# A change to a kernel

A Trainium2 kernel in raw Bass. Each change is traced through the code before it is run; then its result is given, and at the end why.

## The inputs

The reference program's inputs, by name, type and shape:

~~~text
x: float32 [32, 512, 640]
ctx_2048: float32 [32, 77, 1024]
L0_xattn_to_q_w: float32 [640, 640]
L0_xattn_to_k_w: float32 [1024, 640]
L0_xattn_to_v_w: float32 [1024, 640]
L0_xattn_to_k_object_w: float32 [1024, 640]
L0_xattn_to_v_object_w: float32 [1024, 640]
L0_xattn_to_k_others_w: float32 [1024, 640]
L0_xattn_to_v_others_w: float32 [1024, 640]
L0_xattn_to_k_ip_w: float32 [1024, 640]
L0_xattn_to_v_ip_w: float32 [1024, 640]
L0_xattn_to_out_w: float32 [640, 640]
L0_xattn_to_out_b: float32 [640]
~~~

## The kernel

This version passes the check below. Parts that the changes do not touch are left out, as marked.

~~~python
import concourse.bass as bass
from concourse import mybir
from contextlib import ExitStack
F32, F32R = mybir.dt.float32, mybir.dt.float32r
ALU = mybir.AluOpType
ACT = mybir.ActivationFunctionType
AX = mybir.AxisListType
B, S, C = 32, 512, 640
N_TXT, CA = 77, 1024
HD = 32
P = 128
CC = C // P
KC = CA // P
QT = S // P
HG = P // HD
GK = HG * N_TXT
SQ = 32
KB = -(-N_TXT // SQ)
ROW = (HG - 1) * N_TXT + KB * SQ + 1
CQ = C // (P // SQ)
SCALE = HD ** -0.5
TOK = B * N_TXT
HALF = C // 2
DMA = 16
TB = 256
BLOCKS = -(-TOK // TB)
LAST = TOK - (BLOCKS - 1) * TB
HEAD = 2
PAIRS = (BLOCKS - 1 - HEAD) // 2
TAIL = range(HEAD + 2 * PAIRS, BLOCKS)
WSLOTS = 8
CSLOTS = 4
CTILES = TB // P
def orders(*steps):
    return [[(word[0], int(word[1:] or 0)) for word in step.split()] for step in steps]
TENSOR = orders("S0 S1 S2 S3 V Q0 Q1 Q2 Q3 Q4 P7",
                "S0 S1 S2 S3 V Q0 Q1 Q2 Q3 Q4 O0 O1",
                "S0 S1 S2 S3 V Q0 Q1 Q2 Q3 Q4 O2",
                "S0 S1 S2 S3 V Q0 Q1 Q2 Q3 Q4 O3 O4",
                "S0 S1 S2 S3 V O5 Q0 Q1 Q2 Q3 Q4 O6")
SCALAR = orders("S0 S1 V S2 S3 Q",
                "S0 S1 V S2 S3 Q",
                "S0 S1 V S2 S3 Q",
                "S0 S1 V S2 S3 Q X0 X1 X2 X3 X4",
                "S0 S1 V S2 S3 Q")
VECTOR = orders("M0 M1 M2 M3 R0 R1 T0 V R2 T1 R3 T2 Q T3 P7",
                "M0 M1 M2 M3 R0 R1 T0 V R2 T1 R3 T2 Q T3 Y0 O0 Y1 O1",
                "M0 M1 M2 M3 R0 R1 T0 V R2 T1 R3 T2 Q T3 Y2 Y3 O2",
                "M0 M1 M2 M3 R0 R1 T0 V Y4 R2 T1 R3 T2 Q T3 X0 O3 X1 X2 O4",
                "M0 M1 M2 M3 X3 X4 R0 R1 T0 V R2 T1 O5 R3 T2 T3 Q O6")
POOL = orders("N0 N1 N2 N3 C2 C3",
              "N0 N1 N2 N3",
              "N0 N1 N2 N3",
              "N0 N1 N2 N3",
              "N0 N1 N2 N3 B0 B1")
HALVES = 2 * QT
CREDIT = 16
def tokens_of(j):
    return LAST if isinstance(j, int) and j == BLOCKS - 1 else TB
# ... lines 60 to 65 left out
    for j in TAIL:
        body(j, j % 2)
def cross_attention(nc, x, ctx, wq, wk, wv, wo, bias, out):
    k_scratch = nc.dram_tensor("k_scratch", (2, C, TOK), F32, kind="Internal").ap()
    v_scratch = nc.dram_tensor("v_scratch", (TOK, C), F32, kind="Internal").ap()
    p_scratch = nc.dram_tensor("p_scratch", (2, KB, P, HG * P), F32, kind="Internal").ap()
    with ExitStack() as stack:
        def sbuf(name, shape, dtype=F32):
            return stack.enter_context(nc.sbuf_tensor(name, shape, dtype))
        kept = {
            "ident": sbuf("ident", [P, P]),
            "x_raw": sbuf("x_raw", [P, 2, S // SQ, CQ]),
            "wq": sbuf("wq_split", [P, 2, CC, C], F32R),
            "wo": sbuf("wo_split", [P, 2, CC, C], F32R),
        }
        x_loaded = stack.enter_context(nc.semaphore("x_loaded"))
        x_v = x.rearrange("b (n q) (i c) -> b i q n c", q=SQ, i=P // SQ)
        x_rows = x.rearrange("b (t p) c -> b p t c", p=P)
        project_context(nc, ctx, wq, wk, wv, wo, kept, k_scratch, v_scratch, x_v, x_loaded)
        attend(nc, x_v, x_rows, bias, out, kept, k_scratch, v_scratch, p_scratch, x_loaded)
def project_context(nc, ctx, wq, wk, wv, wo, kept, k_scratch, v_scratch, x_v, x_loaded):
    with ExitStack() as stack:
        def sbuf(name, shape, dtype=F32):
            return stack.enter_context(nc.sbuf_tensor(name, shape, dtype))
        def sem(name):
            return stack.enter_context(nc.semaphore(name))
# ... lines 92 to 94 left out
        wv_s = sbuf("wv_split", [P, 2, KC, C], F32R)
        ctx_raw = sbuf("ctx_raw", [P, CSLOTS, CA])
        ctx_t = [sbuf(f"ctx_t{i}", [P, 2, KC, TB], F32R) for i in range(2)]
        k_out = sbuf("k_out", [P, 2, 2, TB])
        v_out = sbuf("v_out", [P, 2, HALF])
        bank = [stack.enter_context(nc.psum_tensor(f"p1_bank{i}", [P, 512], F32)) for i in range(6)]
        t_bank, k_bank, v_bank = bank[0:2], bank[2:4], bank[4:6]
        id_zero, id_ready = sem("id_zero"), sem("id_ready")
        w_loaded = [sem(f"w_loaded{i}") for i in range(WSLOTS)]
        w_high, w_split = sem("w_high"), sem("w_split")
        c_loaded = [sem(f"c_loaded{i}") for i in range(CSLOTS)]
        t_done, t_high, t_split = sem("t_done"), sem("t_high"), sem("t_split")
        k_done, k_high, k_split = sem("k_done"), sem("k_high"), sem("k_split")
        v_done, v_copied = sem("v_done"), sem("v_copied")
        k_stored = [sem(f"k_stored{i}") for i in range(2)]
        v_stored = [sem(f"v_stored{i}") for i in range(2)]
        chunks = ([(wk, wk_s, k) for k in range(KC)] + [(wv, wv_s, k) for k in range(KC)]
                  + [(wq, kept["wq"], k) for k in range(CC)] + [(wo, kept["wo"], k) for k in range(CC)])
        WK_CHUNKS, WKV_CHUNKS = KC, 2 * KC
        def loads_by(n):
            return sum(P // SQ if chunks[i][0] is wq else 1 for i in range(n % WSLOTS, n + 1, WSLOTS))
        def splits_at(j, m):
            if not isinstance(j, int) or j >= HEAD:
                return range(0)
            n0, n1 = [(WK_CHUNKS, WKV_CHUNKS), (WKV_CHUNKS, len(chunks))][j]
            each = -(-(n1 - n0) // CC)
            return range(n0 + m * each, min(n0 + (m + 1) * each, n1))
        TU = KC // 2
        VU = CTILES * 2
        def tiles_of(tokens):
            return [(t0, min(P, tokens - t0)) for t0 in range(0, tokens, P)]
        def v_units(tokens):
            return [(t0, rows, hf) for t0, rows in tiles_of(tokens) for hf in range(2)]
        block = stack.enter_context(nc.Block())
        @block.sync
        def _(sp):
            def load_block(j, parity):
                for i, (t0, rows) in enumerate(tiles_of(tokens_of(j))):
                    slot = parity * CTILES + i
                    if not isinstance(j, int) or j >= 2:
                        sp.wait_ge(t_done, TU * (j - 1))
                    sp.dma_start(ctx_raw[0:rows, slot, :], ctx[bass.ds(j * TB + t0, rows), :])\
                      .then_inc(c_loaded[slot], DMA)
            load_block(0, 0)
            for n, (dram, _, k) in enumerate(chunks):
                if n >= WSLOTS:
                    sp.wait_ge(w_split, n - WSLOTS + 1)
                if dram is wq:
                    for i in range(P // SQ):
                        r = i * CQ + k * SQ
                        sp.dma_start(stage[i * SQ:(i + 1) * SQ, n % WSLOTS, :], dram[r:r + SQ, :])\
                          .then_inc(w_loaded[n % WSLOTS], DMA)
                else:
                    sp.dma_start(stage[:, n % WSLOTS, :], dram[k * P:(k + 1) * P, :])\
                      .then_inc(w_loaded[n % WSLOTS], DMA)
                if n == KC - 1:
                    load_block(1, 1)
                if n == 2 * KC + 1:
                    load_block(2, 0)
            load_block(3, 1)
            sp.wait_ge(w_split, len(chunks))
            for i in range(P // SQ):
                sp.dma_start(kept["x_raw"][i * SQ:(i + 1) * SQ, 0, :, :], x_v[0][i]).then_inc(x_loaded, DMA)
            with sp.Fori(0, PAIRS - 1) as i:
                for half in range(2):
                    load_block(2 * i + (4 + half), half)
            for j in TAIL:
                load_block(j, j % 2)
        @block.gpsimd
        def _(pool):
            nc.gpsimd.memset(ident[:, :], 0.0).then_inc(id_zero, 1)
            pool.wait_ge(id_zero, 1)
            nc.gpsimd.affine_select(out=ident[:, :], in_=ident[:, :], compare_op=ALU.not_equal, fill=1.0,
                                    base=0, pattern=[[-1, P]], channel_multiplier=1).then_inc(id_ready, 1)
            def store(j, parity):
                tokens = tokens_of(j)
                for m in range(CC):
                    slot = (parity * CC + m) % 2
                    pool.wait_ge(k_split, CC * j + m + 1)
                    pool.dma_start(k_scratch[:, m * P:(m + 1) * P, bass.ds(j * TB, tokens)].rearrange("s p t -> p s t"),
                                   k_out[:, slot, :, 0:tokens]).then_inc(k_stored[slot], DMA)
                for u, (t0, rows, hf) in enumerate(v_units(tokens)):
                    pool.wait_ge(v_copied, VU * j + u + 1)
                    pool.dma_start(v_scratch[bass.ds(j * TB + t0, rows), hf * HALF:(hf + 1) * HALF],
                                   v_out[0:rows, u % 2, :]).then_inc(v_stored[u % 2], DMA)
            blocks(pool, store)
            for i in range(2):
                pool.wait_ge(k_stored[i], DMA * (CC * BLOCKS // 2))
                pool.wait_ge(v_stored[i], DMA * (VU * BLOCKS // 2))
        @block.scalar
        def _(act):
            def split_weights(which):
                for n in which:
                    _, dst, k = chunks[n]
                    act.wait_ge(w_loaded[n % WSLOTS], DMA * loads_by(n))
                    nc.scalar.activation(dst[:, 0, k, :], stage[:, n % WSLOTS, :], ACT.Copy).then_inc(w_high, 1)
            def context_high(j, parity, u):
                tokens = tokens_of(j)
                if not isinstance(j, int) or j >= 2:
                    act.wait_ge(v_done, VU * (j - 1))
                act.wait_ge(t_done, TU * j + u + 1)
                nc.scalar.activation(ctx_t[parity][:, 0, 2 * u:2 * u + 2, 0:tokens],
                                     t_bank[u % 2][:, 0:2 * tokens].rearrange("p (k t) -> p k t", k=2),
                                     ACT.Copy).then_inc(t_high, 1)
            def keys_high(j, parity, m):
                slot, tokens = (parity * CC + m) % 2, tokens_of(j)
                act.wait_ge(k_done, CC * j + m + 1)
                if not (isinstance(j, int) and CC * j + m < 2):
                    act.wait_ge(k_stored[slot], DMA // 2 * (CC * j + m - slot))
                nc.scalar.activation(k_out[:, slot, 0, 0:tokens].bitcast(F32R), k_bank[slot][:, 0:tokens],
                                     ACT.Copy, scale=SCALE).then_inc(k_high, 1)
            def values(j):
                for u, (_, rows, _) in enumerate(v_units(tokens_of(j))):
                    act.wait_ge(v_done, VU * j + u + 1)
                    if not (isinstance(j, int) and j == 0 and u < 2):
                        act.wait_ge(v_stored[u % 2], DMA * (VU // 2 * j + u // 2))
                    nc.scalar.activation(v_out[0:rows, u % 2, :], v_bank[u % 2][0:rows, 0:HALF],
                                         ACT.Copy).then_inc(v_copied, 1)
            for u in range(TU):
                context_high(0, 0, u)
            split_weights(range(WK_CHUNKS))
            def body(j, parity):
                for m in range(CC):
                    keys_high(j, parity, m)
                    if m < TU and not (isinstance(j, int) and j == BLOCKS - 1):
                        context_high(j + 1, 1 - parity, m)
                    split_weights(splits_at(j, m))
                values(j)
            blocks(act, body)
        @block.vector
        def _(dve):
            def split_weights(which):
                for n in which:
                    _, dst, k = chunks[n]
                    dve.wait_ge(w_high, n + 1)
                    nc.vector.tensor_tensor(dst[:, 1, k, :], stage[:, n % WSLOTS, :], dst[:, 0, k, :].bitcast(F32),
                                            ALU.subtract).then_inc(w_split, 1)
            def context_low(j, parity, u):
                tokens = tokens_of(j)
                dve.wait_ge(t_high, TU * j + u + 1)
                nc.vector.tensor_tensor(ctx_t[parity][:, 1, 2 * u:2 * u + 2, 0:tokens],
                                        t_bank[u % 2][:, 0:2 * tokens].rearrange("p (k t) -> p k t", k=2),
                                        ctx_t[parity][:, 0, 2 * u:2 * u + 2, 0:tokens].bitcast(F32),
                                        ALU.subtract).then_inc(t_split, 1)
            def keys_low(j, parity, m):
                slot, tokens = (parity * CC + m) % 2, tokens_of(j)
                dve.wait_ge(k_high, CC * j + m + 1)
                nc.vector.scalar_tensor_tensor(out=k_out[:, slot, 1, 0:tokens], in0=k_bank[slot][:, 0:tokens],
                                               scalar=SCALE, in1=k_out[:, slot, 0, 0:tokens], op0=ALU.mult,
                                               op1=ALU.subtract).then_inc(k_split, 1)
            for u in range(TU):
                context_low(0, 0, u)
            split_weights(range(WK_CHUNKS))
            def body(j, parity):
                for m in range(CC):
                    keys_low(j, parity, m)
                    if m < TU and not (isinstance(j, int) and j == BLOCKS - 1):
                        context_low(j + 1, 1 - parity, m)
                    split_weights(splits_at(j, m))
            blocks(dve, body)
        @block.tensor
        def _(pe):
            def transposes(j, parity, u):
                tokens = tokens_of(j)
                if not isinstance(j, int) or TU * j + u >= 2:
                    pe.wait_ge(t_split, TU * j + u - 1)
                for i, (t0, rows) in enumerate(tiles_of(tokens)):
                    slot = parity * CTILES + i
                    if u == 0:
                        pe.wait_ge(c_loaded[slot], DMA // 2 * (j - parity) + DMA)
                    for k in range(2):
                        last = nc.tensor.transpose(t_bank[u % 2][:, k * tokens + t0:k * tokens + t0 + rows],
                                                   ctx_raw[0:rows, slot, (2 * u + k) * P:(2 * u + k + 1) * P],
                                                   ident[0:rows, 0:rows])
                last.then_inc(t_done, 1)
            def keys(j, parity, m):
                slot, tokens = (parity * CC + m) % 2, tokens_of(j)
                if not (isinstance(j, int) and CC * j + m < 2):
                    pe.wait_ge(k_split, CC * j + m - 1)
                n = 0
                for k in range(KC):
                    if m == 0 and isinstance(j, int) and j == 0:
                        pe.wait_ge(w_split, k + 1)
                    if m == 0 and k % 2 == 0:
                        pe.wait_ge(t_split, TU * j + k // 2 + 1)
                    for a, b in ((0, 0), (1, 0), (0, 1)):
                        last = nc.tensor.matmul(k_bank[slot][:, 0:tokens], wk_s[:, a, k, m * P:(m + 1) * P],
                                                ctx_t[parity][:, b, k, 0:tokens], start=n == 0, stop=n == 3 * KC - 1)
                        n += 1
                last.then_inc(k_done, 1)
            def values(j, parity):
                if isinstance(j, int) and j == 0:
                    pe.wait_ge(w_split, WKV_CHUNKS)
                for u, (t0, rows, hf) in enumerate(v_units(tokens_of(j))):
                    if not (isinstance(j, int) and j == 0 and u < 2):
                        pe.wait_ge(v_copied, VU * j + u - 1)
                    n = 0
                    for k in range(KC):
                        for a, b in ((0, 0), (1, 0), (0, 1)):
                            last = nc.tensor.matmul(v_bank[u % 2][0:rows, 0:HALF], ctx_t[parity][:, a, k, t0:t0 + rows],
                                                    wv_s[:, b, k, hf * HALF:(hf + 1) * HALF], start=n == 0,
                                                    stop=n == 3 * KC - 1)
                            n += 1
                    last.then_inc(v_done, 1)
            pe.wait_ge(id_ready, 1)
            for u in range(TU):
                transposes(0, 0, u)
            def body(j, parity):
                for m in range(CC):
                    keys(j, parity, m)
                    if m < TU and not (isinstance(j, int) and j == BLOCKS - 1):
                        transposes(j + 1, 1 - parity, m)
                values(j, parity)
            blocks(pe, body)
def attend(nc, x_v, x_rows, bias, out, kept, k_scratch, v_scratch, p_scratch, x_loaded):
    with ExitStack() as stack:
        def sbuf(name, shape, dtype=F32):
            return stack.enter_context(nc.sbuf_tensor(name, shape, dtype))
        def sem(name):
            return stack.enter_context(nc.semaphore(name))
# ... lines 315 to 317 left out
        x_turned = x_raw[:, 1, :, :].rearrange("p n c -> p (n c)").rearrange("p (c s) -> p c s", s=S)
        x_bias = sbuf("x_bias", [P, 2, QT, C])
        x_t = sbuf("x_t", [P, 2, CC, S], F32R)
        q_t = [sbuf(f"q_t{i}", [P, 2, S], F32R) for i in range(2)]
        k_diag = sbuf("k_diag", [P, 2, CC, GK], F32R)
        v_sb = sbuf("v_sb", [N_TXT, CC, P])
        probs = sbuf("probs", [P, QT, ROW])
        turned = [sbuf(f"turned{i}", [P, KB, HG, QT, SQ]) for i in range(2)]
        probs_t = sbuf("probs_t", [N_TXT, P // SQ, HG, P])
        negmax = sbuf("negmax", [P, 2, QT, HG])
        sums = sbuf("sums", [P, 2, QT, HG])
        rsum = sbuf("rsum", [P, 2, QT, HG])
        o_t = [sbuf(f"o_t{i}", [P, 2, CC, S], F32R) for i in range(2)]
        bank = [stack.enter_context(nc.psum_tensor(f"p2_bank{i}", [P, 512], F32)) for i in range(8)]
        s_bank, q_bank, pv_bank, fill_bank = bank[0:4], bank[4], bank[5], bank[6:8]
        bias_loaded, diag_zero = sem("bias_loaded"), sem("diag_zero")
        k_loaded = [sem(f"k_loaded{i}") for i in range(CC)]
        v_loaded = [sem(f"v_loaded{i}") for i in range(CC)]
        s_done, max_ready, exp_done = sem("s_done"), sem("max_ready"), sem("exp_done")
        rsum_ready, probs_ready = sem("rsum_ready"), sem("probs_ready")
        probs_zero, probs_turned, pv_done = sem("probs_zero"), sem("probs_turned"), sem("pv_done")
        probs_written = [sem(f"probs_written{i}") for i in range(2)]
        probs_read = [sem(f"probs_read{i}") for i in range(2)]
        q_done, q_high, q_ready = sem("q_done"), sem("q_high"), sem("q_ready")
        ot_high, ot_ready = sem("ot_high"), sem("ot_ready")
        xt_turned, xt_high, xt_ready = sem("xt_turned"), sem("xt_high"), sem("xt_ready")
        out_done, out_added = sem("out_done"), sem("out_added")
# ... lines 345 to 348 left out
        def heads_of(t):
            return probs[:, t, 0:GK].rearrange("p (h k) -> p h k", k=N_TXT)
        def tiles_of(columns):
            return columns.rearrange("p (t i q) -> p t i q", t=QT, q=SQ)
        def rows_of(columns):
            return columns.rearrange("p (i t q) -> p t i q", t=QT, q=SQ)
        def squares_of(t):
            whole = probs[:, t, :]
            return bass.AP(whole.tensor, whole.offset, [whole.ap[0], [N_TXT, HG], [SQ, KB], [1, SQ]])
        TILES = CC * QT
# ... lines 359 to 366 left out
        def steps(order, b, parity, age, last):
            for g in range(CC):
                for kind, k in order[g]:
                    left_out = (kind in "OC" and age == 0 or kind == "P" and age < 2 or kind in "XY" and last
                                or kind == "V" and age == 0 and g < 2
                                or kind == "Q" and last and g == CC - 1)
                    if not left_out:
                        yield g, (parity + g) % 2, kind, k
        def before(b, g):
            return (b, g - 2) if g > 1 else (b - 1, CC - 2 + g)
        def after(b, g):
            return (b, g + 1) if g < CC - 1 else (b + 1, 0)
        block = stack.enter_context(nc.Block())
        @block.sync
        def _(sp):
            def load_x(b):
                sp.wait_ge(xt_turned, CC * b)
                for i in range(P // SQ):
                    sp.dma_start(x_blocks[i * SQ:(i + 1) * SQ, :, :], x_v[b][i]).then_inc(x_loaded, DMA)
            def load_x_bias(b, parity):
                sp.wait_ge(out_stored[parity], DMA * QT // 2 * (b - parity) + CREDIT)
                sp.dma_start(x_bias[:, parity, :, :], x_rows[b]).then_inc(x_bias_loaded[parity], DMA)
            def load_k(b, g):
                for h in range(HG):
                    r = g * P + h * HD
                    sp.dma_start(k_diag[h * HD:(h + 1) * HD, :, g, h * N_TXT:(h + 1) * N_TXT].bitcast(F32),
                                 k_scratch[:, r:r + HD, bass.ds(b * N_TXT, N_TXT)].rearrange("s p t -> p s t"))\
                      .then_inc(k_loaded[g], DMA)
            def load_v(b, g):
                sp.dma_start(v_sb[:, g, :], v_scratch[bass.ds(b * N_TXT, N_TXT), g * P:(g + 1) * P])\
                  .then_inc(v_loaded[g], DMA)
            def store_out(b, parity, t):
                sp.wait_ge(out_added, HALVES * b + 2 * t + 2 + CREDIT)
                sp.dma_start(out_v[b][t], x_bias[:, parity, t, :]).then_inc(out_stored[parity], DMA)
# ... lines 401 to 412 left out
            sp.dma_start(bias_all[:, :], bias.rearrange("(a n) -> a n", a=1).broadcast_to([P, C]))\
              .then_inc(bias_loaded, DMA)
            load_x(1)
            for g in range(CC):
                sp.wait_ge(diag_zero, g + 1)
                load_k(0, g)
                load_v(0, g)
            def body(b, parity, age, last):
                for g in range(CC):
                    n, slot = CC * b + g, (parity + g) % 2
                    if not (age == 0 and g < 2):
                        sp.wait_ge(pv_done, n - 1)
                        if g < 2:
                            load_v(b, g + CC - 2)
                        elif not last:
                            load_v(b + 1, g - 2)
                    if not (age == 0 and g == 0):
                        read_probs(n - 1, 1 - slot)
                    for kind, k in TENSOR[(g - 1) % CC]:
                        if kind == "O" and k % 2 == 1 and g > 0 and age > 0:
                            store_out(b - 1, 1 - parity, k // 2)
                        if kind == "O" and k % 2 == 1 and g == 0 and age > 1 or kind == "P" and age > 1:
                            store_out(b - 2, parity, k // 2)
                    if not last:
                        sp.wait_ge(s_done, TILES * b + QT * (g + 1))
                        load_k(b + 1, g)
                    if g == 2:
                        load_x_bias(b, parity)
                    if g == 4 and not (isinstance(b, int) and b + 2 >= B):
                        load_x(b + 2)
                    write_probs(n, slot)
# ... lines 444 to 450 left out
            for i in range(2):
                sp.wait_ge(out_stored[i], DMA * QT * B // 2 + CREDIT)
        @block.gpsimd
        def _(pool):
            for g in range(CC):
                nc.gpsimd.memset(k_diag[:, :, g, :].bitcast(F32), 0.0).then_inc(diag_zero, 1)
            nc.gpsimd.memset(probs[:, :, GK:ROW], 0.0).then_inc(probs_zero, 1)
            pool.sem_inc(out_stored[0], CREDIT)
            pool.sem_inc(out_stored[1], CREDIT)
            pool.wait_ge(bias_loaded, DMA)
            def add_bias(b, parity, t):
                pool.wait_ge(x_bias_loaded[parity], DMA // 2 * (b - parity) + DMA)
                nc.gpsimd.tensor_tensor(x_bias[:, parity, t, :], x_bias[:, parity, t, :], bias_all[:, :],
                                        ALU.add).then_inc(x_bias_ready, 1)
            def normalise(b, g, slot, t):
                pool.wait_ge(rsum_ready, TILES * b + QT * g + t + 1)
                nc.gpsimd.tensor_tensor(heads_of(t), heads_of(t),
                                        rsum[:, slot, t, :].unsqueeze(2).to_broadcast([P, HG, N_TXT]),
                                        ALU.mult).then_inc(probs_ready, 1)
            def body(b, parity, age, last):
                for g, slot, kind, k in steps(POOL, b, parity, age, last):
                    if kind == "N":
                        normalise(b, g, slot, k)
                    elif kind == "B":
                        add_bias(b, parity, k)
                    elif kind == "C":
                        add_bias(b - 1, 1 - parity, k)
            batches(pool, body)
            for t in (2, 3):
                add_bias(B - 1, (B - 1) % 2, t)
        @block.scalar
        def _(act):
            def exps(b, g, slot, t):
                act.wait_ge(max_ready, TILES * b + QT * g + t + 1)
                if not (isinstance(b, int) and CC * b + g == 0):
                    act.wait_ge(probs_turned, TILES * b + QT * (g - 1) + t + 1)
                for h in range(HG):
                    last = nc.scalar.activation(heads_of(t)[:, h, :], s_bank[t][:, h * N_TXT:(h + 1) * N_TXT],
                                                ACT.Exp, bias=negmax[:, slot, t, h:h + 1],
                                                accum_out=sums[:, slot, t, h:h + 1])
                last.then_inc(exp_done, 1)
            def q_high_part(n, slot):
                act.wait_ge(q_done, n + 1)
                nc.scalar.activation(tiles_of(q_t[slot][:, 0, :]), rows_of(q_bank[:, :]), ACT.Copy).then_inc(q_high, 1)
            def ot_high_part(b, g, parity):
                act.wait_ge(pv_done, CC * b + g + 1)
                nc.scalar.activation(o_t[parity][:, 0, g, :], pv_bank[:, :], ACT.Copy).then_inc(ot_high, 1)
            def xt_high_part(b, c):
                act.wait_ge(xt_turned, CC * b + c + 1)
                if not (isinstance(b, int) and b == 0):
                    act.wait_ge(q_done, CC * b)
                nc.scalar.activation(x_t[:, 0, c, :], x_turned[:, c, :], ACT.Copy).then_inc(xt_high, 1)
            for c in range(CC):
                xt_high_part(0, c)
            q_high_part(0, 0)
            def body(b, parity, age, last):
                for g, slot, kind, k in steps(SCALAR, b, parity, age, last):
                    if kind == "S":
                        exps(b, g, slot, k)
                    elif kind == "Q":
                        q_high_part(CC * b + g + 1, 1 - slot)
                    elif kind == "V":
                        ot_high_part(*before(b, g), parity if g > 1 else 1 - parity)
                    elif kind == "X":
                        xt_high_part(b + 1, k)
            batches(act, body)
            for g in (CC - 2, CC - 1):
                ot_high_part(B - 1, g, (B - 1) % 2)
        @block.vector
        def _(dve):
            def maxima(b, g, slot, t):
                dve.wait_ge(s_done, TILES * b + QT * g + t + 1)
                nc.vector.tensor_reduce(negmax[:, slot, t, :],
                                        s_bank[t][:, 0:GK].rearrange("p (h k) -> p h k", k=N_TXT),
                                        AX.X, ALU.max, negate=True).then_inc(max_ready, 1)
            def reciprocals(b, g, slot, t):
                dve.wait_ge(exp_done, TILES * b + QT * g + t + 1)
                nc.vector.reciprocal(rsum[:, slot, t, :], sums[:, slot, t, :]).then_inc(rsum_ready, 1)
            def turn_probs(b, g, slot, t):
                n = CC * b + g
                if isinstance(n, int) and n == 0 and t == 0:
                    dve.wait_ge(probs_zero, 1)
                dve.wait_ge(probs_ready, TILES * b + QT * g + t + 1)
                if t == 0 and not (isinstance(n, int) and n < 2):
                    dve.wait_ge(probs_written[slot], DMA // 2 * (n - slot))
                nc.vector.transpose(turned[slot][:, :, :, t, :].rearrange("p k h q -> p h k q"),
                                    squares_of(t)).then_inc(probs_turned, 1)
            def q_low_part(n, slot):
                dve.wait_ge(q_high, n + 1)
                nc.vector.tensor_tensor(tiles_of(q_t[slot][:, 1, :]), rows_of(q_bank[:, :]),
                                        tiles_of(q_t[slot][:, 0, :].bitcast(F32)), ALU.subtract).then_inc(q_ready, 1)
            def ot_low_part(b, g, parity):
                dve.wait_ge(ot_high, CC * b + g + 1)
                nc.vector.tensor_tensor(o_t[parity][:, 1, g, :], pv_bank[:, :], o_t[parity][:, 0, g, :].bitcast(F32),
                                        ALU.subtract).then_inc(ot_ready, 1)
            def turn_x(b, c):
                if c == 0:
                    dve.wait_ge(x_loaded, DMA * (P // SQ) * (b + 1))
                nc.vector.transpose(x_turned[:, c, :].rearrange("p (n q) -> p n q", q=SQ),
                                    x_blocks[:, :, c * SQ:(c + 1) * SQ]).then_inc(xt_turned, 1)
            def xt_low_part(b, c):
                dve.wait_ge(xt_high, CC * b + c + 1)
                nc.vector.tensor_tensor(x_t[:, 1, c, :], x_turned[:, c, :], x_t[:, 0, c, :].bitcast(F32),
                                        ALU.subtract).then_inc(xt_ready, 1)
# ... lines 555 to 562 left out
                turn_x(0, c)
            for c in range(CC):
                xt_low_part(0, c)
            q_low_part(0, 0)
            def body(b, parity, age, last):
                for g, slot, kind, k in steps(VECTOR, b, parity, age, last):
                    if kind == "M":
                        maxima(b, g, slot, k)
                    elif kind == "R":
                        reciprocals(b, g, slot, k)
                    elif kind == "T":
                        turn_probs(b, g, slot, k)
                    elif kind == "Q":
                        q_low_part(CC * b + g + 1, 1 - slot)
                    elif kind == "V":
                        ot_low_part(*before(b, g), parity if g > 1 else 1 - parity)
                    elif kind == "X":
                        xt_low_part(b + 1, k)
                    elif kind == "Y":
                        turn_x(b + 1, k)
                    elif kind == "O":
                        add_output(b - 1, k, 1 - parity, fill_bank[k % 2])
                    elif kind == "P":
                        add_output(b - 2, k, parity, fill_bank[k % 2])
# ... lines 587 to 593 left out
        def _(pe):
            PASSES = ((0, 0), (1, 0), (0, 1))
            def project_q(b, g, c):
                if g == 0:
                    pe.wait_ge(xt_ready, CC * b + c + 1)
                if c == 0 and not (isinstance(b, int) and CC * b + g == 0):
                    pe.wait_ge(q_ready, CC * b + g)
                for i, (w, a) in enumerate(PASSES):
                    last = nc.tensor.matmul(q_bank[:, :], wq_s[:, w, c, g * P:(g + 1) * P], x_t[:, a, c, :],
                                            start=c == 0 and i == 0, stop=c == CC - 1 and i == 2)
                if c == CC - 1:
                    last.then_inc(q_done, 1)
            def scores(b, g, slot, t):
                if t == 0:
                    pe.wait_ge(q_ready, CC * b + g + 1)
                    pe.wait_ge(k_loaded[g], HG * DMA * (b + 1))
                if not (isinstance(b, int) and CC * b + g == 0):
                    pe.wait_ge(exp_done, TILES * b + QT * (g - 1) + t + 1)
                for i, (q, k) in enumerate(PASSES):
                    last = nc.tensor.matmul(s_bank[t][:, 0:GK], q_t[slot][:, q, t * P:(t + 1) * P],
                                            k_diag[:, k, g, :], start=i == 0, stop=i == 2)
                last.then_inc(s_done, 1)
            def sum_values(b, g, slot):
                n = CC * b + g
                pe.wait_ge(v_loaded[g], DMA * (b + 1))
                if not (isinstance(b, int) and n == 0):
                    pe.wait_ge(ot_ready, n)
                pe.wait_ge(probs_read[slot], DMA * KB // 2 * (n - slot) + DMA * KB)
                for h in range(HG):
                    last = nc.tensor.matmul(pv_bank[h * HD:(h + 1) * HD, :], v_sb[:, g, h * HD:(h + 1) * HD],
                                            probs_t[:, :, h, :], start=True, stop=True)
                last.then_inc(pv_done, 1)
# ... lines 626 to 641 left out
            def body(b, parity, age, last):
                for g, slot, kind, k in steps(TENSOR, b, parity, age, last):
                    if kind == "S":
                        scores(b, g, slot, k)
                    elif kind == "Q":
                        project_q(*after(b, g), k)
                    elif kind == "V":
                        sum_values(*before(b, g), slot)
                    elif kind == "O":
                        project_out(b - 1, k, 1 - parity, fill_bank[k % 2])
                    elif kind == "P":
                        project_out(b - 2, k, parity, fill_bank[k % 2])
# ... lines 654 to 659 left out
_INS = ["x", "ctx_2048", "L0_xattn_to_q_w", "L0_xattn_to_k_w", "L0_xattn_to_v_w", "L0_xattn_to_out_w",
        "L0_xattn_to_out_b"]
def kernel(**inputs):
# ... lines 663 to 668 left out
    x, ctx, wq, wk, wv, wo, bias = (
        nc.dram_tensor(f"in_{n}", arrays[f"in_{n}"].shape, F32, kind="ExternalInput").ap() for n in _INS)
    out = nc.dram_tensor("out", (B, S, C), F32, kind="ExternalOutput").ap()
# ... lines 672 to 675 left out
~~~

## The check

Each version is built for the chip and then run in the instruction-level simulator with its race detector on. The run must end, and the outputs must be finite and agree with the reference within bounds. A version can fail by a data race, a semaphore race, a deadlock, NaN or inf, wrong values, a read of memory that it has not written, or a refusal by the build. The simulator fills memory that was never written with NaN and refuses most reads of bytes that still belong to an earlier tile. The race detector takes semaphore waits and drains, with what follows from them, as order. Queue order serves between TensorE's matmuls and transposes, except in the row-tile case below; on another engine it does not order a compute instruction's write after an earlier compute instruction's read, whatever the distance. It also counts as data races, when nothing orders them, two engines on one PSUM bank and 32-partition quadrant, reads included; two matmuls from different row tiles of one tiling mode into one bank and quadrant; and two Pool instructions in which different Q7 cores both read or both write the same 16 partitions, the cores being counted from each operand's start partition. A wait on an engine's compute instruction covers its earlier compute instructions. Most reads of SBUF or PSUM bytes last written under another tensor's name are refused, padding included.

## Change 1, to the kernel above

~~~diff
--- before.py
+++ after.py
@@ -33,21 +33,21 @@
 CTILES = TB // P
 def orders(*steps):
     return [[(word[0], int(word[1:] or 0)) for word in step.split()] for step in steps]
-TENSOR = orders("S0 S1 S2 S3 V Q0 Q1 Q2 Q3 Q4 P7",
-                "S0 S1 S2 S3 V Q0 Q1 Q2 Q3 Q4 O0 O1",
-                "S0 S1 S2 S3 V Q0 Q1 Q2 Q3 Q4 O2",
-                "S0 S1 S2 S3 V Q0 Q1 Q2 Q3 Q4 O3 O4",
-                "S0 S1 S2 S3 V O5 Q0 Q1 Q2 Q3 Q4 O6")
+TENSOR = orders("S V Q0 Q1 Q2 Q3 Q4 P7",
+                "S V Q0 Q1 Q2 Q3 Q4 O0 O1",
+                "S V Q0 Q1 Q2 Q3 Q4 O2",
+                "S V Q0 Q1 Q2 Q3 Q4 O3 O4",
+                "S V O5 Q0 Q1 Q2 Q3 Q4 O6")
 SCALAR = orders("S0 S1 V S2 S3 Q",
                 "S0 S1 V S2 S3 Q",
                 "S0 S1 V S2 S3 Q",
                 "S0 S1 V S2 S3 Q X0 X1 X2 X3 X4",
                 "S0 S1 V S2 S3 Q")
-VECTOR = orders("M0 M1 M2 M3 R0 R1 T0 V R2 T1 R3 T2 Q T3 P7",
-                "M0 M1 M2 M3 R0 R1 T0 V R2 T1 R3 T2 Q T3 Y0 O0 Y1 O1",
-                "M0 M1 M2 M3 R0 R1 T0 V R2 T1 R3 T2 Q T3 Y2 Y3 O2",
-                "M0 M1 M2 M3 R0 R1 T0 V Y4 R2 T1 R3 T2 Q T3 X0 O3 X1 X2 O4",
-                "M0 M1 M2 M3 X3 X4 R0 R1 T0 V R2 T1 O5 R3 T2 T3 Q O6")
+VECTOR = orders("M0 M1 M2 M3 R0 R1 T0 V R2 T1 R3 T2 T3 P7",
+                "M0 M1 M2 M3 R0 R1 T0 V R2 T1 R3 T2 T3 Y0 O0 Y1 O1",
+                "M0 M1 M2 M3 R0 R1 T0 V R2 T1 R3 T2 T3 Y2 Y3 O2",
+                "M0 M1 M2 M3 R0 R1 T0 V Y4 R2 T1 R3 T2 T3 X0 O3 X1 X2 O4",
+                "M0 M1 M2 M3 X3 X4 R0 R1 T0 V R2 T1 O5 R3 T2 T3 O6")
 POOL = orders("N0 N1 N2 N3 C2 C3",
               "N0 N1 N2 N3",
               "N0 N1 N2 N3",
@@ -66,7 +66,7 @@
     for j in TAIL:
         body(j, j % 2)
 def cross_attention(nc, x, ctx, wq, wk, wv, wo, bias, out):
-    k_scratch = nc.dram_tensor("k_scratch", (2, C, TOK), F32, kind="Internal").ap()
+    k_scratch = nc.dram_tensor("k_scratch", (C, TOK), F32, kind="Internal").ap()
     v_scratch = nc.dram_tensor("v_scratch", (TOK, C), F32, kind="Internal").ap()
     p_scratch = nc.dram_tensor("p_scratch", (2, KB, P, HG * P), F32, kind="Internal").ap()
     with ExitStack() as stack:
@@ -95,7 +95,7 @@
         wv_s = sbuf("wv_split", [P, 2, KC, C], F32R)
         ctx_raw = sbuf("ctx_raw", [P, CSLOTS, CA])
         ctx_t = [sbuf(f"ctx_t{i}", [P, 2, KC, TB], F32R) for i in range(2)]
-        k_out = sbuf("k_out", [P, 2, 2, TB])
+        k_out = sbuf("k_out", [P, 2, TB])
         v_out = sbuf("v_out", [P, 2, HALF])
         bank = [stack.enter_context(nc.psum_tensor(f"p1_bank{i}", [P, 512], F32)) for i in range(6)]
         t_bank, k_bank, v_bank = bank[0:2], bank[2:4], bank[4:6]
@@ -104,7 +104,7 @@
         w_high, w_split = sem("w_high"), sem("w_split")
         c_loaded = [sem(f"c_loaded{i}") for i in range(CSLOTS)]
         t_done, t_high, t_split = sem("t_done"), sem("t_high"), sem("t_split")
-        k_done, k_high, k_split = sem("k_done"), sem("k_high"), sem("k_split")
+        k_done, k_copied = sem("k_done"), sem("k_copied")
         v_done, v_copied = sem("v_done"), sem("v_copied")
         k_stored = [sem(f"k_stored{i}") for i in range(2)]
         v_stored = [sem(f"v_stored{i}") for i in range(2)]
@@ -170,9 +170,9 @@
                 tokens = tokens_of(j)
                 for m in range(CC):
                     slot = (parity * CC + m) % 2
-                    pool.wait_ge(k_split, CC * j + m + 1)
-                    pool.dma_start(k_scratch[:, m * P:(m + 1) * P, bass.ds(j * TB, tokens)].rearrange("s p t -> p s t"),
-                                   k_out[:, slot, :, 0:tokens]).then_inc(k_stored[slot], DMA)
+                    pool.wait_ge(k_copied, CC * j + m + 1)
+                    pool.dma_start(k_scratch[m * P:(m + 1) * P, bass.ds(j * TB, tokens)],
+                                   k_out[:, slot, 0:tokens]).then_inc(k_stored[slot], DMA)
                 for u, (t0, rows, hf) in enumerate(v_units(tokens)):
                     pool.wait_ge(v_copied, VU * j + u + 1)
                     pool.dma_start(v_scratch[bass.ds(j * TB + t0, rows), hf * HALF:(hf + 1) * HALF],
@@ -196,13 +196,13 @@
                 nc.scalar.activation(ctx_t[parity][:, 0, 2 * u:2 * u + 2, 0:tokens],
                                      t_bank[u % 2][:, 0:2 * tokens].rearrange("p (k t) -> p k t", k=2),
                                      ACT.Copy).then_inc(t_high, 1)
-            def keys_high(j, parity, m):
+            def keys_out(j, parity, m):
                 slot, tokens = (parity * CC + m) % 2, tokens_of(j)
                 act.wait_ge(k_done, CC * j + m + 1)
                 if not (isinstance(j, int) and CC * j + m < 2):
                     act.wait_ge(k_stored[slot], DMA // 2 * (CC * j + m - slot))
-                nc.scalar.activation(k_out[:, slot, 0, 0:tokens].bitcast(F32R), k_bank[slot][:, 0:tokens],
-                                     ACT.Copy, scale=SCALE).then_inc(k_high, 1)
+                nc.scalar.activation(k_out[:, slot, 0:tokens], k_bank[slot][:, 0:tokens],
+                                     ACT.Copy, scale=SCALE).then_inc(k_copied, 1)
             def values(j):
                 for u, (_, rows, _) in enumerate(v_units(tokens_of(j))):
                     act.wait_ge(v_done, VU * j + u + 1)
@@ -215,7 +215,7 @@
             split_weights(range(WK_CHUNKS))
             def body(j, parity):
                 for m in range(CC):
-                    keys_high(j, parity, m)
+                    keys_out(j, parity, m)
                     if m < TU and not (isinstance(j, int) and j == BLOCKS - 1):
                         context_high(j + 1, 1 - parity, m)
                     split_weights(splits_at(j, m))
@@ -236,18 +236,11 @@
                                         t_bank[u % 2][:, 0:2 * tokens].rearrange("p (k t) -> p k t", k=2),
                                         ctx_t[parity][:, 0, 2 * u:2 * u + 2, 0:tokens].bitcast(F32),
                                         ALU.subtract).then_inc(t_split, 1)
-            def keys_low(j, parity, m):
-                slot, tokens = (parity * CC + m) % 2, tokens_of(j)
-                dve.wait_ge(k_high, CC * j + m + 1)
-                nc.vector.scalar_tensor_tensor(out=k_out[:, slot, 1, 0:tokens], in0=k_bank[slot][:, 0:tokens],
-                                               scalar=SCALE, in1=k_out[:, slot, 0, 0:tokens], op0=ALU.mult,
-                                               op1=ALU.subtract).then_inc(k_split, 1)
             for u in range(TU):
                 context_low(0, 0, u)
             split_weights(range(WK_CHUNKS))
             def body(j, parity):
                 for m in range(CC):
-                    keys_low(j, parity, m)
                     if m < TU and not (isinstance(j, int) and j == BLOCKS - 1):
                         context_low(j + 1, 1 - parity, m)
                     split_weights(splits_at(j, m))
@@ -270,7 +263,7 @@
             def keys(j, parity, m):
                 slot, tokens = (parity * CC + m) % 2, tokens_of(j)
                 if not (isinstance(j, int) and CC * j + m < 2):
-                    pe.wait_ge(k_split, CC * j + m - 1)
+                    pe.wait_ge(k_copied, CC * j + m - 1)
                 n = 0
                 for k in range(KC):
                     if m == 0 and isinstance(j, int) and j == 0:
@@ -318,8 +311,8 @@
         x_turned = x_raw[:, 1, :, :].rearrange("p n c -> p (n c)").rearrange("p (c s) -> p c s", s=S)
         x_bias = sbuf("x_bias", [P, 2, QT, C])
         x_t = sbuf("x_t", [P, 2, CC, S], F32R)
-        q_t = [sbuf(f"q_t{i}", [P, 2, S], F32R) for i in range(2)]
-        k_diag = sbuf("k_diag", [P, 2, CC, GK], F32R)
+        q_t = [sbuf(f"q_t{i}", [P, S]) for i in range(2)]
+        k_sb = [sbuf(f"k_sb{i}", [P, CC, N_TXT]) for i in range(2)]
         v_sb = sbuf("v_sb", [N_TXT, CC, P])
         probs = sbuf("probs", [P, QT, ROW])
         turned = [sbuf(f"turned{i}", [P, KB, HG, QT, SQ]) for i in range(2)]
@@ -328,17 +321,18 @@
         sums = sbuf("sums", [P, 2, QT, HG])
         rsum = sbuf("rsum", [P, 2, QT, HG])
         o_t = [sbuf(f"o_t{i}", [P, 2, CC, S], F32R) for i in range(2)]
-        bank = [stack.enter_context(nc.psum_tensor(f"p2_bank{i}", [P, 512], F32)) for i in range(8)]
-        s_bank, q_bank, pv_bank, fill_bank = bank[0:4], bank[4], bank[5], bank[6:8]
-        bias_loaded, diag_zero = sem("bias_loaded"), sem("diag_zero")
-        k_loaded = [sem(f"k_loaded{i}") for i in range(CC)]
+        bank = [stack.enter_context(nc.psum_tensor(f"p2_bank{i}", [P, 512], F32)) for i in range(4)]
+        s_bank = stack.enter_context(nc.psum_tensor("p2_scores", [P, HG, 512], F32))
+        q_bank, pv_bank, fill_bank = bank[0], bank[1], bank[2:4]
+        bias_loaded = sem("bias_loaded")
+        k_loaded = [sem(f"k_loaded{i}") for i in range(2)]
         v_loaded = [sem(f"v_loaded{i}") for i in range(CC)]
-        s_done, max_ready, exp_done = sem("s_done"), sem("max_ready"), sem("exp_done")
+        scores_clear, s_done, max_ready, exp_done = sem("scores_clear"), sem("s_done"), sem("max_ready"), sem("exp_done")
         rsum_ready, probs_ready = sem("rsum_ready"), sem("probs_ready")
         probs_zero, probs_turned, pv_done = sem("probs_zero"), sem("probs_turned"), sem("pv_done")
         probs_written = [sem(f"probs_written{i}") for i in range(2)]
         probs_read = [sem(f"probs_read{i}") for i in range(2)]
-        q_done, q_high, q_ready = sem("q_done"), sem("q_high"), sem("q_ready")
+        q_done, q_ready = sem("q_done"), sem("q_ready")
         ot_high, ot_ready = sem("ot_high"), sem("ot_ready")
         xt_turned, xt_high, xt_ready = sem("xt_turned"), sem("xt_high"), sem("xt_ready")
         out_done, out_added = sem("out_done"), sem("out_added")
@@ -386,12 +380,10 @@
             def load_x_bias(b, parity):
                 sp.wait_ge(out_stored[parity], DMA * QT // 2 * (b - parity) + CREDIT)
                 sp.dma_start(x_bias[:, parity, :, :], x_rows[b]).then_inc(x_bias_loaded[parity], DMA)
-            def load_k(b, g):
-                for h in range(HG):
-                    r = g * P + h * HD
-                    sp.dma_start(k_diag[h * HD:(h + 1) * HD, :, g, h * N_TXT:(h + 1) * N_TXT].bitcast(F32),
-                                 k_scratch[:, r:r + HD, bass.ds(b * N_TXT, N_TXT)].rearrange("s p t -> p s t"))\
-                      .then_inc(k_loaded[g], DMA)
+            def load_k(b, parity):
+                sp.dma_start(k_sb[parity][:, :, :],
+                             k_scratch[:, bass.ds(b * N_TXT, N_TXT)].rearrange("(g p) t -> p g t", p=P))\
+                  .then_inc(k_loaded[parity], DMA)
             def load_v(b, g):
                 sp.dma_start(v_sb[:, g, :], v_scratch[bass.ds(b * N_TXT, N_TXT), g * P:(g + 1) * P])\
                   .then_inc(v_loaded[g], DMA)
@@ -413,9 +405,8 @@
             sp.dma_start(bias_all[:, :], bias.rearrange("(a n) -> a n", a=1).broadcast_to([P, C]))\
               .then_inc(bias_loaded, DMA)
             load_x(1)
+            load_k(0, 0)
             for g in range(CC):
-                sp.wait_ge(diag_zero, g + 1)
-                load_k(0, g)
                 load_v(0, g)
             def body(b, parity, age, last):
                 for g in range(CC):
@@ -433,9 +424,10 @@
                             store_out(b - 1, 1 - parity, k // 2)
                         if kind == "O" and k % 2 == 1 and g == 0 and age > 1 or kind == "P" and age > 1:
                             store_out(b - 2, parity, k // 2)
-                    if not last:
-                        sp.wait_ge(s_done, TILES * b + QT * (g + 1))
-                        load_k(b + 1, g)
+                    if g == 0 and not last:
+                        if age > 0:
+                            sp.wait_ge(s_done, CC * b)
+                        load_k(b + 1, 1 - parity)
                     if g == 2:
                         load_x_bias(b, parity)
                     if g == 4 and not (isinstance(b, int) and b + 2 >= B):
@@ -452,8 +444,6 @@
                 sp.wait_ge(out_stored[i], DMA * QT * B // 2 + CREDIT)
         @block.gpsimd
         def _(pool):
-            for g in range(CC):
-                nc.gpsimd.memset(k_diag[:, :, g, :].bitcast(F32), 0.0).then_inc(diag_zero, 1)
             nc.gpsimd.memset(probs[:, :, GK:ROW], 0.0).then_inc(probs_zero, 1)
             pool.sem_inc(out_stored[0], CREDIT)
             pool.sem_inc(out_stored[1], CREDIT)
@@ -485,13 +475,15 @@
                 if not (isinstance(b, int) and CC * b + g == 0):
                     act.wait_ge(probs_turned, TILES * b + QT * (g - 1) + t + 1)
                 for h in range(HG):
-                    last = nc.scalar.activation(heads_of(t)[:, h, :], s_bank[t][:, h * N_TXT:(h + 1) * N_TXT],
+                    last = nc.scalar.activation(heads_of(t)[:, h, :], s_bank[:, h, t * N_TXT:(t + 1) * N_TXT],
                                                 ACT.Exp, bias=negmax[:, slot, t, h:h + 1],
                                                 accum_out=sums[:, slot, t, h:h + 1])
                 last.then_inc(exp_done, 1)
-            def q_high_part(n, slot):
+            def copy_q(n, slot):
                 act.wait_ge(q_done, n + 1)
-                nc.scalar.activation(tiles_of(q_t[slot][:, 0, :]), rows_of(q_bank[:, :]), ACT.Copy).then_inc(q_high, 1)
+                if not (isinstance(n, int) and n < 2):
+                    act.wait_ge(s_done, n - 1)
+                nc.scalar.activation(tiles_of(q_t[slot][:, :]), rows_of(q_bank[:, :]), ACT.Copy).then_inc(q_ready, 1)
             def ot_high_part(b, g, parity):
                 act.wait_ge(pv_done, CC * b + g + 1)
                 nc.scalar.activation(o_t[parity][:, 0, g, :], pv_bank[:, :], ACT.Copy).then_inc(ot_high, 1)
@@ -502,13 +494,13 @@
                 nc.scalar.activation(x_t[:, 0, c, :], x_turned[:, c, :], ACT.Copy).then_inc(xt_high, 1)
             for c in range(CC):
                 xt_high_part(0, c)
-            q_high_part(0, 0)
+            copy_q(0, 0)
             def body(b, parity, age, last):
                 for g, slot, kind, k in steps(SCALAR, b, parity, age, last):
                     if kind == "S":
                         exps(b, g, slot, k)
                     elif kind == "Q":
-                        q_high_part(CC * b + g + 1, 1 - slot)
+                        copy_q(CC * b + g + 1, 1 - slot)
                     elif kind == "V":
                         ot_high_part(*before(b, g), parity if g > 1 else 1 - parity)
                     elif kind == "X":
@@ -519,9 +511,8 @@
         @block.vector
         def _(dve):
             def maxima(b, g, slot, t):
-                dve.wait_ge(s_done, TILES * b + QT * g + t + 1)
-                nc.vector.tensor_reduce(negmax[:, slot, t, :],
-                                        s_bank[t][:, 0:GK].rearrange("p (h k) -> p h k", k=N_TXT),
+                dve.wait_ge(s_done, CC * b + g + 1)
+                nc.vector.tensor_reduce(negmax[:, slot, t, :], s_bank[:, :, t * N_TXT:(t + 1) * N_TXT],
                                         AX.X, ALU.max, negate=True).then_inc(max_ready, 1)
             def reciprocals(b, g, slot, t):
                 dve.wait_ge(exp_done, TILES * b + QT * g + t + 1)
@@ -535,10 +526,6 @@
                     dve.wait_ge(probs_written[slot], DMA // 2 * (n - slot))
                 nc.vector.transpose(turned[slot][:, :, :, t, :].rearrange("p k h q -> p h k q"),
                                     squares_of(t)).then_inc(probs_turned, 1)
-            def q_low_part(n, slot):
-                dve.wait_ge(q_high, n + 1)
-                nc.vector.tensor_tensor(tiles_of(q_t[slot][:, 1, :]), rows_of(q_bank[:, :]),
-                                        tiles_of(q_t[slot][:, 0, :].bitcast(F32)), ALU.subtract).then_inc(q_ready, 1)
             def ot_low_part(b, g, parity):
                 dve.wait_ge(ot_high, CC * b + g + 1)
                 nc.vector.tensor_tensor(o_t[parity][:, 1, g, :], pv_bank[:, :], o_t[parity][:, 0, g, :].bitcast(F32),
@@ -563,7 +550,6 @@
                 turn_x(0, c)
             for c in range(CC):
                 xt_low_part(0, c)
-            q_low_part(0, 0)
             def body(b, parity, age, last):
                 for g, slot, kind, k in steps(VECTOR, b, parity, age, last):
                     if kind == "M":
@@ -572,8 +558,6 @@
                         reciprocals(b, g, slot, k)
                     elif kind == "T":
                         turn_probs(b, g, slot, k)
-                    elif kind == "Q":
-                        q_low_part(CC * b + g + 1, 1 - slot)
                     elif kind == "V":
                         ot_low_part(*before(b, g), parity if g > 1 else 1 - parity)
                     elif kind == "X":
@@ -603,15 +587,19 @@
                                             start=c == 0 and i == 0, stop=c == CC - 1 and i == 2)
                 if c == CC - 1:
                     last.then_inc(q_done, 1)
-            def scores(b, g, slot, t):
-                if t == 0:
-                    pe.wait_ge(q_ready, CC * b + g + 1)
-                    pe.wait_ge(k_loaded[g], HG * DMA * (b + 1))
+            def scores(b, g, slot, parity):
+                if g == 0:
+                    pe.wait_ge(k_loaded[parity], DMA // 2 * (b - parity) + DMA)
                 if not (isinstance(b, int) and CC * b + g == 0):
-                    pe.wait_ge(exp_done, TILES * b + QT * (g - 1) + t + 1)
-                for i, (q, k) in enumerate(PASSES):
-                    last = nc.tensor.matmul(s_bank[t][:, 0:GK], q_t[slot][:, q, t * P:(t + 1) * P],
-                                            k_diag[:, k, g, :], start=i == 0, stop=i == 2)
+                    pe.wait_ge(exp_done, TILES * b + QT * g)
+                pe.wait_ge(q_ready, CC * b + g + 1)
+                pe.sem_inc(scores_clear, 1)
+                for t in range(QT):
+                    for h in range(HG):
+                        rows = slice(h * HD, (h + 1) * HD)
+                        last = nc.tensor.matmul(s_bank[:, h, t * N_TXT:(t + 1) * N_TXT],
+                                                q_t[slot][rows, t * P:(t + 1) * P], k_sb[parity][rows, g, :],
+                                                start=True, stop=True)
                 last.then_inc(s_done, 1)
             def sum_values(b, g, slot):
                 n = CC * b + g
@@ -642,7 +630,7 @@
             def body(b, parity, age, last):
                 for g, slot, kind, k in steps(TENSOR, b, parity, age, last):
                     if kind == "S":
-                        scores(b, g, slot, k)
+                        scores(b, g, slot, parity)
                     elif kind == "Q":
                         project_q(*after(b, g), k)
                     elif kind == "V":
~~~

### Trace

1. Hunks in order.
- TENSOR: `S0..S3` become one `S`. VECTOR loses `Q`.
- `k_scratch` becomes `(C, TOK)` and `k_out` becomes `[P, 2, TB]`. `k_high` and `k_split` become `k_copied`.
- The Pool store and PE `keys` wait on `k_copied`. `keys_out` writes plain F32. `keys_low` is removed.
- `q_t` becomes `[P, S]` F32. `k_diag` is replaced by two `k_sb` of `[P, CC, N_TXT]`.
- PSUM: four single banks plus `s_bank` `[P, HG, 512]`. `k_loaded` has 2 semaphores, `scores_clear` is new, and `diag_zero` and `q_high` are gone.
- `load_k` is one DMA per batch, issued at `g == 0` after `s_done >= CC * b`. The `k_diag` memsets are removed.
- `exps` and `maxima` read `s_bank[:, h, t*77:(t+1)*77]`. `copy_q` replaces the high and low parts of q.
- `scores` issues 16 matmuls per group and increments `s_done` once.

2. Constants. CC=5, QT=4, HG=4, HD=32, TILES=20, TOK=2464, BLOCKS=10. PSUM holds 4 + 4 = 8 banks, which fits. Each head h owns one 512-column fp32 bank, and tiles use columns 0..308 of it. `bank`, `s_bank`, `k_sb` and `q_t` are written before they are read: `k_sb` by `load_k`, `q_t` by `copy_q`, `s_bank` by `scores`. SBUF shrinks.

3. Phase 1, `k_bank[slot]`. With n = 5j+m, slot = (5·parity+m)%2 = n%2. PE `keys` n waits `k_copied >= n-1`, which means copy n-2 is complete. That copy is now the only reader of the bank, so the overwrite is ordered. For n=2 the wait is 1, and for n=49 it is 48.

4. Phase 1, `k_out[:, slot]`. `keys_out` waits `k_stored[slot] >= 8*(n-slot)`. For n=2 that is 16 (store 0), and for n=3 it is 16 on slot 1 (store 1). The Pool store waits `k_copied >= n+1`. The final count is 16·25 per slot, which matches `DMA * (CC * BLOCKS // 2)` = 400. The removed `keys_low` carried only the `k_high` wait. `context_low` keeps its `t_high` wait and `split_weights` keeps `w_high`. `context_low` rewrites `ctx_t[..][:, 1]` after `t_high`, and `t_high` follows ScalarE's `v_done` wait, so the order survives.

5. `load_k`. `load_k(0,0)` brings `k_loaded[0]` to 16, and PE b=0 waits 8·0+16 = 16. At b=0, g=0, `load_k(1,1)` fills a fresh buffer, and PE b=1 waits `k_loaded[1] >= 16`. At b=1, SP waits `s_done >= 5`, meaning all batch-0 scores are done, then overwrites `k_sb[0]`. PE b=2 waits 8·2+16 = 32. Can `k_loaded[0]` reach 32 while the wait for 16 is open? No, because the second load follows `s_done >= 5`, which follows that wait. The rearrange `(g p) t -> p g t` puts channel g·128+p on partition p, so `rows` picks head h.

6. `scores`, operands. lhsT is `q_t[slot][rows, t*128:(t+1)*128]`, K=32, M=128. rhs is `k_sb[parity][rows, g, :]`, K=32, N=77. Both start at partition 0, 32, 64 or 96, which the Trainium skill, TensorE: Matmul & The Clock Gate, gives as legal row positions. Do different row tiles share a bank? Row tile h writes only `s_bank[:, h, ...]`, one bank each, so they do not. The four tiles t in one bank come from the same row tile, each with `start=True, stop=True`, so nothing accumulates.

7. `scores` against earlier readers. Group n waits `exp_done >= 20b+4g = 4n`, so all exps of group n-1 are complete. Those exps followed `max_ready` up to 4n, so the maxima are done too. `q_ready >= n+1` covers `copy_q`. `scores_clear` is incremented and no printed line waits on it.

8. `copy_q`. It waits `q_done >= n+1` and `s_done >= n-1`. The second wait means scores n-2, the last reader of `q_t[slot]`, is done. `project_q` waits `q_ready >= n` before reusing `q_bank`, and ScalarE is now the only reader of that bank.

9. Is there a cycle? In group 0, PE S needs `q_ready` 1 from the prologue. DVE M0..M3 need `s_done` 1. ScalarE S0..S3 need `max_ready` 1..4, and its Q needs `q_done` 2, which PE reaches after S. Group 1 S needs `exp_done` 4 and `q_ready` 2, both reachable. PE V of group n needs `probs_read` from SP, and SP's new wait `s_done >= 5b` refers to the previous batch. The printed waits form no cycle. `read_probs`, `write_probs`, `batches`, `blocks`, `add_output` and `project_out` are left out, so their waits are not traced.

10. The readers of `s_bank` among themselves. Before the change, `maxima` t read bank `s_bank[t]` and `exps` t read the same bank after `max_ready`, so M1 and S0 touched different banks. Now `maxima` t reads `s_bank[:, :, t*77:(t+1)*77]`, which spans all four banks and all 128 partitions. `exps` t reads `s_bank[:, h, t*77:(t+1)*77]` for h = 0..3, also all four banks.

11. Group b=0, g=0 by hand.
- DVE M0 waits `s_done >= 1`, reads columns 0..77 of banks h=0..3, and sets `max_ready` to 1.
- ScalarE S0 waits only `max_ready >= 1`, since the `probs_turned` wait is skipped for n=0. It reads columns 0..77 of bank 0, then banks 1, 2 and 3.
- DVE M1 waits only `s_done >= 1`, which is already met, and reads columns 77..154 of the same four banks. M2 and M3 follow likewise.

12. Does anything order S0 against M1? S0 would need `max_ready >= 2`, and it asks for 1. M1 would need `exp_done`, and the first DVE wait on it is R0, after M3. Neither direction is ordered. The check counts two engines on one bank and quadrant as a race, reads included. The Trainium skill, PSUM — Partial Sum Buffer, reports that a ScalarE read with a VectorE read collides even on disjoint columns. S1 against M2 and M3, and S2 against M3, are unordered in the same way. In later groups the `probs_turned` wait refers to group n-1 and adds no order against M1 of group n.

13. Values. The scores use a single plain-fp32 product with SCALE already applied to k. `negmax[:, slot, t, :]` has one entry per head, matching the h axis. No wrong index shows.

14. Weighing. Phase 1, the k loads, the q handoff and the row-tile banks all close on quoted waits, and no build refusal appears in the printed lines. The unordered ScalarE and VectorE reads of the `p2_scores` banks exist on every schedule from the first group of batch 0. The forecast is a data race by PSUM bank conflict between `exps` t=0 and `maxima` t=1.

Verdict before the run: it fails with a data race (chance of passing: 4 in 100).

### Result

The version failed with a data race.

~~~text
PsumBankConflict: PSUM bank conflict (core 0): Activation READ(p2_scores) and the earlier DVE READ(p2_scores) both use PSUM bank 4, partitions 0-31, and nothing orders them: the earlier instruction is DVE instruction #80 and engine Activation is only synchronized with DVE instructions through #77.
Prior Instruction I-4672 : DVE TensorReduce wait:S[s_done]>=1 out=[dt.float32@negmax_set+12:[[32, 128], [1, 4]]] in=[dt.float32@p2_scores_set+231:[[2048, 128], [512, 4], [1, 77]]] op=AluOpType.max axis=AxisListType.X negate=True  update:S[max_ready]++1
Current Instruction I-3551 : ACT Activation wait:S[max_ready]>=1 out=[dt.float32@probs_set:[[1312, 128], [1, 77]], dt.float32@sums_set:[[32, 128], [1, 1]]] in=[dt.float32@p2_scores_set:[[2048, 128], [1, 77]], dt.float32@negmax_set:[[32, 128], [1, 1]], 1, 0] func=ActivationFunctionType.Exp 
~~~

## Why change 1 failed

Another version passed the same check. Against the failing version:

~~~diff
--- before.py
+++ after.py
@@ -43,11 +43,11 @@
                 "S0 S1 V S2 S3 Q",
                 "S0 S1 V S2 S3 Q X0 X1 X2 X3 X4",
                 "S0 S1 V S2 S3 Q")
-VECTOR = orders("M0 M1 M2 M3 R0 R1 T0 V R2 T1 R3 T2 T3 P7",
-                "M0 M1 M2 M3 R0 R1 T0 V R2 T1 R3 T2 T3 Y0 O0 Y1 O1",
-                "M0 M1 M2 M3 R0 R1 T0 V R2 T1 R3 T2 T3 Y2 Y3 O2",
-                "M0 M1 M2 M3 R0 R1 T0 V Y4 R2 T1 R3 T2 T3 X0 O3 X1 X2 O4",
-                "M0 M1 M2 M3 X3 X4 R0 R1 T0 V R2 T1 O5 R3 T2 T3 O6")
+VECTOR = orders("M R0 R1 T0 V R2 T1 R3 T2 T3 P7",
+                "M R0 R1 T0 V R2 T1 R3 T2 T3 Y0 O0 Y1 O1",
+                "M R0 R1 T0 V R2 T1 R3 T2 T3 Y2 Y3 O2",
+                "M R0 R1 T0 V Y4 R2 T1 R3 T2 T3 X0 O3 X1 X2 O4",
+                "M X3 X4 R0 R1 T0 V R2 T1 O5 R3 T2 T3 O6")
 POOL = orders("N0 N1 N2 N3 C2 C3",
               "N0 N1 N2 N3",
               "N0 N1 N2 N3",
@@ -471,7 +471,8 @@
         @block.scalar
         def _(act):
             def exps(b, g, slot, t):
-                act.wait_ge(max_ready, TILES * b + QT * g + t + 1)
+                if t == 0:
+                    act.wait_ge(max_ready, CC * b + g + 1)
                 if not (isinstance(b, int) and CC * b + g == 0):
                     act.wait_ge(probs_turned, TILES * b + QT * (g - 1) + t + 1)
                 for h in range(HG):
@@ -510,9 +511,10 @@
                 ot_high_part(B - 1, g, (B - 1) % 2)
         @block.vector
         def _(dve):
-            def maxima(b, g, slot, t):
+            def maxima(b, g, slot):
                 dve.wait_ge(s_done, CC * b + g + 1)
-                nc.vector.tensor_reduce(negmax[:, slot, t, :], s_bank[:, :, t * N_TXT:(t + 1) * N_TXT],
+                nc.vector.tensor_reduce(negmax[:, slot, :, :],
+                                        s_bank[:, :, 0:QT * N_TXT].rearrange("p h (t k) -> p t h k", k=N_TXT),
                                         AX.X, ALU.max, negate=True).then_inc(max_ready, 1)
             def reciprocals(b, g, slot, t):
                 dve.wait_ge(exp_done, TILES * b + QT * g + t + 1)
@@ -553,7 +555,7 @@
             def body(b, parity, age, last):
                 for g, slot, kind, k in steps(VECTOR, b, parity, age, last):
                     if kind == "M":
-                        maxima(b, g, slot, k)
+                        maxima(b, g, slot)
                     elif kind == "R":
                         reciprocals(b, g, slot, k)
                     elif kind == "T":
~~~

The change puts each head in its own bank of `p2_scores` and each query tile t in columns of every bank. `maxima` reads `s_bank[:, :, t * N_TXT:(t + 1) * N_TXT]`, all four banks, after `s_done` only. Of its own group's reduces, `exps` t waits only for `max_ready >= TILES * b + QT * g + t + 1`.

In the first group, I-3551 is the exp of t=0, h=0, waiting `max_ready>=1`. I-4672 is the reduce of t=3: input offset 231 = 3·77, `negmax` offset 12 = 3·4. ScalarE is synchronized through DVE #77, the first reduce; #80 is the fourth. Both read bank 4, in disjoint columns. The check counts two engines on one bank and quadrant as a race, reads included. In the passing kernel `s_bank[t]` gave each tile its own bank, so the per-tile wait sufficed.

The repair merges the four reduces into one `M` over `0:QT * N_TXT`, and `exps` waits `max_ready >= CC * b + g + 1` at `t == 0`. In each group VectorE's only read of these banks then completes before ScalarE's first, which cures the fault.

A chip would be harmed when the reads overlap (not run): the Trainium skill, PSUM — Partial Sum Buffer, reports that a ScalarE read with a VectorE read collides even on disjoint columns, with an error status and wrong data.

The trace in hindsight. Steps 10 to 12 decided it: each reduce and each tile's exps now span all four banks of `p2_scores`, and the first exp waits only for `max_ready` 1. Step 14 named `maxima` t=1 as the partner; the message names t=3, unordered against the same exp for the same reason. Step 9 left the waits of left-out functions untraced. The passing version changes only the maxima, their entries in `VECTOR` and the wait of `exps` on them, and it passed, so the check finds no cycle there, and no second fault in phase 1, the k loads, the q handoff or the row-tile banks.

To carry over. When a change re-lays a PSUM tensor so that tiles which had their own banks now share banks, list every ScalarE and VectorE reader by bank and check that the per-tile waits still keep the two engines apart, reads against reads included.
